# A change to a kernel

A Trainium2 kernel in raw Bass. Each change is traced through the code before it is run; then its result is given, and at the end why.

## The inputs

From the reference program:

~~~python
kernel_name = 'mk_seq_postln_d2_jaxref_r8_0aea3e'
~~~

The reference program's inputs, by name, type and shape:

~~~text
L0_attn_x: float32 [16, 512, 128]
L0_attn_Wqkv: float32 [384, 128]
L0_attn_Wproj: float32 [128, 128]
L0_attn_bproj: float32 [128]
L0_ffn_gate_w: float32 [8, 128]
L0_ffn_gate_b: float32 [8]
L0_ffn_expert_w: float32 [8, 128, 128]
L0_ffn_expert_b: float32 [8, 128]
L1_attn_Wkqv: float32 [16, 128, 264]
L1_attn_bkqv: float32 [16, 264]
L1_attn_Wp: float32 [128, 128]
L1_attn_bp: float32 [128]
L1_ffn_centroid: float32 [8, 128]
L1_ffn_Wg: float32 [8, 128, 342]
L1_ffn_bg: float32 [8, 342]
L1_ffn_W1: float32 [8, 128, 342]
L1_ffn_b1: float32 [8, 342]
L1_ffn_W2: float32 [8, 342, 128]
L1_ffn_b2: float32 [8, 128]
~~~

## The kernel

This version passes the check below. Parts that the changes do not touch are left out, as marked.

~~~python
from contextlib import ExitStack
import concourse.bass as bass
from concourse import mybir
ALU = mybir.AluOpType
ACT = mybir.ActivationFunctionType
F32 = mybir.dt.float32
BF16 = mybir.dt.bfloat16
F16 = mybir.dt.float16
U32 = mybir.dt.uint32
I32 = mybir.dt.int32
AX_X = mybir.AxisListType.X
P = 128
H = 16
DH = P // H
# ... lines 15 to 20 stand in the diff
def wait_alone(eng, semaphore, count, passed):
    eng.wait_ge(semaphore, count)
    eng.sem_inc(passed, 1)
# ... lines 24 to 33 left out
        self.listed_tiles = 2 * self.tiles + E
        assert self.chunk * self.chunks == hidden and self.blocks == 4
def layer0(nc, sh, xT_in, wqkv, wproj, bproj, gate_w, gate_b, expert_w, expert_b, wv1, wqT, wkT, bq, keep):
# ... lines 37 to 43 stand in the diff
            return ctx.enter_context(nc.sbuf_tensor(name, shape, dt))
        def pb(name):
            return ctx.enter_context(nc.psum_tensor(name, [P, 4 * P], F32))
        def sem(name):
            sems.append(nc.alloc_semaphore(name))
            return sems[-1]
# ... lines 50 to 52 left out
        gatew_sb = sb("gatew_sb", [P, E])
        gateb_sb = sb("gateb_sb", [1, 2 * E])
        expw_sb = sb("expw_sb", [P, E * P])
# ... lines 56 to 62 stand in the diff
        xres = [sb(f"xres{j}", [P, 2 * P]) for j in range(2)]
        kv = [sb(f"kv{j}", [P, 2 * 2 * P]) for j in range(2)]
        qk_prod = sb("qk_prod", [P, 2 * HH * DH])
        pv_prod = sb("pv_prod", [P, 2 * HH * DH])
        score_max = sb("score_max", [P, 2 * H])
        shifted = sb("shifted", [P, 2 * HH])
        exps = sb("exps", [P, 2 * HH])
        exp_sum, exp_rec = sb("exp_sum", [P, 2 * H]), sb("exp_rec", [P, 2 * H])
        probs = sb("probs", [P, 2 * HH])
        attnT = sb("attnT", [P, 2 * P])
        stats1, mv1, var1 = sb("stats1", [P, 12]), sb("mv1", [P, 4]), sb("var1", [P, 2])
# ... lines 74 to 82 stand in the diff
        r2T = sb("r2T", [P, 2 * P])
        stats2, mv2, var2 = sb("stats2", [P, 12]), sb("mv2", [P, 4]), sb("var2", [P, 2])
        mean2, rstd2, shift2 = sb("mean2", [P, 2]), sb("rstd2", [P, 2]), sb("shift2", [P, 2])
# ... lines 86 to 90 left out
        ps_front = pb("ps_front0")
        ps_tail = pb("ps_tail")
        ps_y = [pb(f"ps_y{i}") for i in range(2)]
# ... lines 94 to 101 stand in the diff
        consts_made, passed, sp_passed = sem("consts_made"), sem("passed"), sem("sp_passed")
        pool_passed = sem("pool_passed")
        ident_zeroed = sem("ident_zeroed")
# ... lines 105 to 112 left out
        pv_multiplied, pv_summed = sem("pv_multiplied"), sem("pv_summed")
# ... lines 114 to 116 left out
        probs_ready, oT_sb, r1_ps = sem("probs_ready"), sem("oT_sb"), sem("r1_ps")
        stats1_made, moments1, var1_ready, rstd1_made, shift1_ready = (
            sem("stats1_made"), sem("moments1"), sem("var1_ready"), sem("rstd1_made"), sem("shift1_ready"))
# ... lines 120 to 125 stand in the diff
            sem("stats2_made"), sem("moments2"), sem("var2_ready"), sem("rstd2_made"), sem("shift2_ready"))
# ... lines 127 to 133 stand in the diff
            for s in range(5):
                one(s)
            with eng.Fori(2, NP // 2 - 1) as u:
# ... lines 137 to 140 left out
        def before(u, j, k):
            return u + (j - k) // 2, (j - k) % 2
        def first(u, j, s):
            return isinstance(u, int) and 2 * u + j == s
        v_heads = v_all[:, :].rearrange("p (b h k c) -> p b h k c", h=H, k=sh.blocks, c=DH + 1)
        def tile(t, a, n=P):
            return t[:, a * n:(a + 1) * n]
        with nc.Block() as block:
            @block.sync
            def _(sp):
                def load(u, j):
                    s = 2 * u + j
                    when(sp, qkv_ps, 2 * (s - 1))
                    sp.sem_inc(sp_passed, 1)
                    sp.dma_start(xT[j][:, :], xT_in[:, bass.ds(s * 2 * P, 2 * P)]).then_inc(xT_loaded[j], 16)
                def load_residual(u, j):
                    s = 2 * u + j
                    when(sp, r1_ps, s - 1)
                    sp.sem_inc(sp_passed, 1)
# ... lines 160 to 183 left out
            @block.gpsimd
            def _(pool):
                pool.memset(ident[:, :], 0.0).then_inc(ident_zeroed, 1)
# ... lines 187 to 194 stand in the diff
                pool.memset(v_all[:, :], 1.0).then_inc(v_set, 1)
                pool.wait_ge(consts_made, 5)
                def by_head(t):
                    return t[:, :].rearrange("p (h g) -> p h g", g=H)
# ... lines 199 to 218 stand in the diff
                    s = 2 * u + j
                    wait_alone(pool, moments1, 2 * (s + 1), pool_passed)
                    when(pool, x1_ready, 2 * s)
                    pool.tensor_tensor(var1[:, :], pairs(mv1)[:, :, 1], eps_pair[:, :], ALU.add)\
                        .then_inc(var1_ready, 1)
                    pool.tensor_scalar(mean1[:, :], pairs(mv1)[:, :, 0], -1.0, 0.0, ALU.mult, ALU.add)\
# ... lines 225 to 229 left out
                    pool.tensor_tensor(shift1[:, :], mean1[:, :], rstd1[:, :], ALU.mult).then_inc(shift1_ready, 1)
                def inverse2(u, j):
                    s = 2 * u + j
                    wait_alone(pool, moments2, 2 * (s + 1), pool_passed)
                    when(pool, x2_ready, 2 * s)
                    pool.tensor_tensor(var2[:, :], pairs(mv2)[:, :, 1], eps_pair[:, :], ALU.add)\
                        .then_inc(var2_ready, 1)
                    pool.tensor_scalar(mean2[:, :], pairs(mv2)[:, :, 0], -1.0, 0.0, ALU.mult, ALU.add)\
# ... lines 238 to 242 left out
                    pool.tensor_tensor(shift2[:, :], mean2[:, :], rstd2[:, :], ALU.mult).then_inc(shift2_ready, 1)
                def bias_residual(u, j):
                    s = 2 * u + j
                    pool.wait_ge(xres_loaded[j], 16 * (u + 1))
                    pool.sem_inc(pool_passed, 1)
                    pool.tensor_tensor(xres[j][:, :], xres[j][:, :], bproj_sb[:, :].to_broadcast([P, 2 * P]), ALU.add)\
                        .then_inc(xres_biased, 1)
                def step(u, j, part):
                    if part[3]:
# ... lines 252 to 259 stand in the diff
                        bias_residual(u, j)
                pool.wait_ge(weights_in, 16 * NWEIGHTS)
                steps(pool, step)
            @block.tensor
            def _(pe):
# ... lines 265 to 275 left out
                def qkv_products(u, j, a):
                    s = 2 * u + j
                    pe.wait_ge(xT_loaded[j], 16 * (u + 1))
                    when(pe, qk_multiplied, 2 * (s - 1) + a + 1)
                    pe.matmul(ps_qkv[a][:, 0:3 * P], tile(xT[j], a), wqkv_sb[:, :], start=True,
# ... lines 281 to 292 stand in the diff
                def project(u, j):
                    s = 2 * u + j
                    pe.wait_ge(oT_sb, s + 1)
# ... lines 296 to 313 left out
                def four_experts(u, j, a, half):
# ... lines 315 to 317 left out
                    when(pe, gated_ready, 4 * s + 2 * a + half - 1)
                    pe.matmul(ps_y[half][:, :], tile(x1T, a), expw_sb[:, half * 4 * P:(half + 1) * 4 * P],
                              start=True, stop=True).then_inc(experts_ps, 1)
                def logits(u, j):
                    s = 2 * u + j
                    pe.wait_ge(x1T_sb, s + 1)
                    pe.matmul(ps_logits, ones[0:1, 0:P], gateb_sb[:, :], start=True, stop=False)
                    for a in range(2):
                        mm = pe.matmul(tile(ps_logits, a, E), tile(x1T, a), gatew_sb[:, :], start=False, stop=(a == 1))
                    mm.then_inc(logits_ps, 1)
                def turn_gates(u, j):
# ... lines 329 to 331 left out
                    for a in range(2):
                        mm = pe.transpose(tile(ps_gT, a), tile(gates, a, E), ident[:, :])
# ... lines 334 to 401 left out
                pe.wait_ge(consts_made, 5)
                pe.wait_ge(weights_in, 16 * NWEIGHTS)
                steps(pe, step)
            @block.scalar
# ... lines 406 to 412 stand in the diff
                    s = 2 * u + j
                    act.wait_ge(pv_summed, 2 * (s + 1))
                    when(act, r1_ps, s)
                    act.copy(attnT[:, :], ps_oT).then_inc(oT_sb, 1)
                def exponentials(u, j):
                    s = 2 * u + j
                    when(act, probs_ready, s)
                    for a in range(2):
                        act.wait_ge(scores_shifted, 2 * s + a + 1)
                        act.activation(tile(exps, a, HH), tile(shifted, a, HH), ACT.Exp, scale=0.125)\
                           .then_inc(exps_ready, 1)
                def norm1(u, j):
# ... lines 425 to 427 left out
                    for a in range(2):
                        act.activation(tile(x1[j], a), tile(ps_r1, a), ACT.Identity, bias=shift1[:, a:a + 1],
# ... lines 430 to 435 left out
                def gate_exp(u, j):
                    s = 2 * u + j
                    for a in range(2):
# ... lines 439 to 444 stand in the diff
                    when(act, r2T_ps, 2 * (s - 1) + a + 1)
                    act.wait_ge(experts_ps, 4 * s + 2 * a + half + 1)
                    for e in range(4 * half, 4 * half + 4):
                        last = act.activation(tile(gated[a], e), tile(ps_y[half], e % 4), ACT.Copy,
                                              scale=gates[:, a * E + e:a * E + e + 1])
# ... lines 450 to 460 left out
                def norm2(u, j):
# ... lines 462 to 464 left out
                    for a in range(2):
                        act.activation(tile(x2[j], a), tile(ps_r2, a), ACT.Identity, bias=shift2[:, a:a + 1],
# ... lines 467 to 473 left out
                def copy_v(u, j):
# ... lines 475 to 478 left out
                    for a in range(2):
                        act.copy(v_heads[:, bass.ds(u, 1), :, 2 * j + a:2 * j + a + 1, 0:DH]
                                 .rearrange("p b h k c -> p (b h k) c"),
                                 tile(ps_v, a).rearrange("p (h c) -> p h c", h=H)).then_inc(v_sb, 1)
                def copy_matrices():
# ... lines 484 to 487 left out
                    act.mul(mb_all[:, :], ps_m[0][:, 0:H], SCALE).then_inc(mb_sb, 1)
# ... lines 489 to 525 left out
            def _(dve):
                dve.wait_ge(consts_made, 5)
                def by_head(t, n=H):
                    return t.rearrange("p (h g) -> p h g", g=n)
                def moments_1(u, j):
# ... lines 531 to 533 left out
                    dve.sem_inc(passed, 1)
# ... lines 535 to 537 left out
                    for a in range(2):
                        wait_alone(dve, stats1_made, 2 * s + a + 1, passed)
                        dve.bn_aggr(tile(mv1, a, 2), tile(stats1, a, 6)).then_inc(moments1, 1)
                def moments_2(u, j):
# ... lines 542 to 544 left out
                    dve.sem_inc(passed, 1)
# ... lines 546 to 548 left out
                    for a in range(2):
                        wait_alone(dve, stats2_made, 2 * s + a + 1, passed)
                        dve.bn_aggr(tile(mv2, a, 2), tile(stats2, a, 6)).then_inc(moments2, 1)
                def qk_products(u, j, a):
# ... lines 553 to 555 left out
                    dve.tensor_tensor(
                        tile(qk_prod, a, HH * DH).rearrange("p (h g d) -> p h g d", h=H, g=H),
                        ps_qkv[a][:, 0:P].rearrange("p (h d) -> p h d", h=H).unsqueeze(2)
                        .to_broadcast([P, H, H, DH]),
                        kv[j][:, 2 * a * P:(2 * a + 1) * P].rearrange("p (g d) -> p g d", g=H)
                        .unsqueeze(1).to_broadcast([P, H, H, DH]), ALU.mult).then_inc(qk_multiplied, 1)
                def gate(u, j):
                    s = 2 * u + j
                    base = GATE_STEPS * s
                    dve.wait_ge(logits_ps, s + 1)
                    when(dve, gates_ready, s)
# ... lines 567 to 601 stand in the diff
                    dve.wait_ge(qk_multiplied, 2 * (s + 1))
                    when(dve, scores_shifted, 2 * s)
                    when(dve, r2T_sb, s - 2)
                    dve.tensor_reduce(ps_scores[:, :], by_head(qk_prod[:, :], DH), AX_X, ALU.add)\
                       .then_inc(scores_summed, 1)
                def find_max(u, j):
                    s = 2 * u + j
                    dve.wait_ge(scores_summed, s + 1)
                    dve.tensor_reduce(score_max[:, :], by_head(ps_scores[:, :]), AX_X, ALU.max).then_inc(max_found, 1)
                def shift_scores(u, j):
# ... lines 612 to 614 left out
                    for a in range(2):
                        dve.tensor_tensor(by_head(tile(shifted, a, HH)), by_head(tile(ps_scores, a, HH)),
                                          tile(score_max, a, H).unsqueeze(2).to_broadcast([P, H, H]),
                                          ALU.subtract).then_inc(scores_shifted, 1)
                def exp_sums(u, j):
                    s = 2 * u + j
                    when(dve, recips_ready, s)
                    for a in range(2):
                        dve.wait_ge(exps_ready, 2 * s + a + 1)
                        dve.tensor_reduce(tile(exp_sum, a, H), by_head(tile(exps, a, HH)), AX_X, ALU.add)\
                           .then_inc(exps_summed, 1)
                def exp_recips(u, j):
# ... lines 627 to 629 left out
                    dve.reciprocal(exp_rec[:, :], exp_sum[:, :]).then_inc(recips_ready, 1)
# ... lines 631 to 662 left out
def earlier(u, j, p, stride=2):
# ... lines 664 to 666 left out
def attention1(nc, sh, wp, wpT, bp, bv1, cT, keep, routing, expert_loads):
    xT_all, v_all, ident, m_all, mb_all = keep
    rows_dram, tile_expert, tile_row = routing
    S, B, NG = sh.seq, sh.blocks, sh.batches
# ... lines 671 to 673 left out
    PV = DH + 1
    PARTS = 3
    RAISE = 2.0 ** 15
    SCALE = float(P) ** -0.5
    with ExitStack() as ctx:
        def sb(name, shape, dt=F32):
            return ctx.enter_context(nc.sbuf_tensor(name, shape, dt))
        def sem(name):
            return ctx.enter_context(nc.semaphore(name))
# ... lines 683 to 685 left out
        probs = [sb(f"p{i}", [P, (i + 1) * P]) for i in range(B)]
# ... lines 687 to 702 left out
        saT, x2T, bias = sb("saT", [P, S]), sb("r_x2T", [P, S]), sb("r_bias", [P, 1])
# ... lines 704 to 713 left out
        half, dist = sb("r_half", [P, 2 * B]), sb("r_dist", [P, 2 * B])
# ... lines 715 to 718 left out
        top, top_idx, top_idxf = sb("r_top", [P, B * 8]), sb("r_top_idx", [P, B * 8], U32), sb("r_top_idxf", [P, B * 8])
        iota = sb("r_iota", [P, 2 * B * E])
        picked, picked16 = sb("r_picked", [P, 2 * B * E]), sb("picked16", [P, (B + 1) * E], BF16)
        before16, ones16 = sb("before16", [P, P], BF16), sb("ones16", [P, P], BF16)
        list_base, base = sb("list_base", [P, E]), sb("base", [P, E])
        place, masked = sb("place", [P, B * E]), sb("masked", [P, 2 * B * E])
        slot, slot_idx = sb("slot", [P, 2 * B]), sb("slot_idx", [P, 2 * B], U32)
        ids = [sb(f"ids{r}", [P, NT], U32) for r in range(2)]
# ... lines 727 to 747 left out
        sp_passed, pool_passed, act_passed = sem("r_sp_passed"), sem("r_pool_passed"), sem("r_act_passed")
# ... lines 749 to 753 left out
        consts_zeroed, consts_made = sem("b_consts_zeroed"), sem("b_consts_made")
# ... lines 755 to 762 left out
        passed, passed_dve = sem("b_passed"), sem("b_passed_dve")
# ... lines 764 to 778 left out
        def before(b, h, n):
            return (b + (h - n) // H, (h - n) % H)
# ... lines 781 to 786 left out
        sa_heads = sa[:, :].rearrange("p (i h c) -> p h i c", h=H, c=DH)
        def ps_half(g, a):
            return ps_s3 if g == NG - 1 and a == 1 else ps_r
        with nc.Block() as block:
# ... lines 791 to 810 left out
            def _(pool):
                pool.memset(mask[:, :], 0.0).then_inc(consts_zeroed, 1)
                pool.wait_ge(consts_zeroed, 1)
                pool.affine_select(out=mask[:, 3 * P:4 * P], in_=mask[:, 3 * P:4 * P], compare_op=ALU.is_ge,
                                   fill=MASKED, base=0, pattern=[[-1, P]], channel_multiplier=1)\
                    .then_inc(consts_made, 1)
                def split_values(b, h):
# ... lines 818 to 823 left out
                    pool.sem_inc(passed, 1)
                    pool.tensor_copy(parts[:, :, 0, :], values).then_inc(v_parts_ready, 1)
                    wait_alone(pool, v_parts_ready, 3 * k + 1, passed)
                    pool.tensor_tensor(rest, values, parts[:, :, 0, :], ALU.subtract).then_inc(v_rest_step, 1)
                    wait_alone(pool, v_rest_step, k + 1, passed)
# ... lines 829 to 832 left out
                def bias_x2T(g):
                    pool.wait_ge(c_ready, 5)
                    when(pool, proj_ps, 2 * g)
                    pool.sem_inc(pool_passed, 1)
                    pool.tensor_tensor(x2T[:, :], xT_all[:, bass.ds(g * S, S)], bias[:, :].to_broadcast([P, S]), ALU.add)\
                        .then_inc(x2T_sb, 1)
                def inverse(g, a):
# ... lines 840 to 843 left out
                    pool.tensor_tensor(var[a][:, :], moment[:, :, 1], eps_pair[:, :], ALU.add).then_inc(inverse_step, 1)
                    pool.tensor_scalar(negm[a][:, :], moment[:, :, 0], -1.0, 0.0, ALU.mult, ALU.add)\
                        .then_inc(inverse_step, 1)
                    pool.tensor_scalar(var_d[a][:, :], moment[:, :, 1], float(P), 0.0, ALU.mult, ALU.add)\
# ... lines 848 to 851 left out
                    pool.tensor_scalar(half_rstd[a][:, :], rstd[a][:, :], 0.5, 0.0, ALU.mult, ALU.add)\
                        .then_inc(inverse_step, 1)
                    pool.tensor_tensor(rstd_sq[a][:, :], rstd[a][:, :], rstd[a][:, :], ALU.mult)\
                        .then_inc(inverse_step, 1)
                    pool.wait_ge(inverse_step, count + 5)
                    pool.tensor_tensor(shift[a][:, :], negm[a][:, :], half_rstd[a][:, :], ALU.mult)\
                        .then_inc(inverse_step, 1)
                    pool.wait_ge(inverse_step, count + 6)
                    pool.tensor_tensor(norm_sq[a][:, :], var_d[a][:, :], rstd_sq[a][:, :], ALU.mult)\
                        .then_inc(inverse_step, 1)
                    pool.wait_ge(inverse_step, count + 8)
                    pool.tensor_tensor(blk(added, a, 2 * E).rearrange("p (i c) -> p i c", c=E),
                                       csq[:, :].unsqueeze(1).to_broadcast([P, 2, E]),
                                       norm_sq[a][:, :].unsqueeze(2).to_broadcast([P, 2, E]), ALU.add)\
                        .then_inc(inverse_step, 1)
                def distances(g):
                    wait_alone(pool, pick_step, PICK * g + 2 + B, pool_passed)
                    pool.tensor_tensor(by_tile(dist, 2), by_tile(top, 8)[:, :, 0:2], by_tile(half, 2), ALU.pow)\
# ... lines 870 to 872 left out
                    pool.sem_inc(pool_passed, 1)
                    pool.tensor_tensor(wdiff[:, :], by_tile(dist, 2)[:, :, 1], by_tile(dist, 2)[:, :, 0], ALU.subtract)\
                        .then_inc(wdiff_step, 1)
                def denominators(g):
                    pool.wait_ge(wexp_ready, g + 1)
                    when(pool, weight_ready, 2 * g)
                    pool.sem_inc(pool_passed, 1)
                    pool.tensor_scalar(wden[:, :], wexp[:, :], 1.0, 0.0, ALU.add, ALU.add).then_inc(wden_ready, 1)
                def second_weights(g):
                    pool.wait_ge(weight_ready, 2 * g + 1)
                    when(pool, scattered, 16 * 2 * B * g)
                    pool.sem_inc(pool_passed, 1)
                    pool.tensor_tensor(by_tile(rows[1], ROW)[:, :, P], wexp[:, :], by_tile(rows[0], ROW)[:, :, P],
                                       ALU.mult).then_inc(weight_ready, 1)
                def make_rows(g):
                    wait_alone(pool, normed, B * (g + 1), pool_passed)
                    when(pool, scattered, 16 * 2 * B * g)
                    pool.sem_inc(pool_passed, 1)
                    pool.tensor_copy(by_tile(rows[1], ROW)[:, :, 0:P], by_tile(rows[0], ROW)[:, :, 0:P])\
                        .then_inc(rows_ready, 1)
                    for r in range(2):
                        pool.tensor_copy(by_tile(rows[r], ROW)[:, :, P + 1].bitcast(U32), ids[r][:, bass.ds(g * B, B)])\
                            .then_inc(rows_ready, 1)
                def scatter(g, places):
                    pool.wait_ge(slots_ready, g + 1)
                    wait_alone(pool, rows_ready, 3 * (g + 1), pool_passed)
                    wait_alone(pool, weight_ready, 2 * (g + 1), pool_passed)
# ... lines 900 to 932 left out
                pool.iota(iota[:, :], pattern=[[0, 2 * B], [1, E]], base=0, channel_multiplier=0,
                          allow_small_or_imprecise_dtypes=True).then_inc(r_made, 1)
                for r in range(2):
                    pool.iota(ids[r][:, :], pattern=[[2 * P, NT]], base=r, channel_multiplier=2)\
# ... lines 937 to 940 left out
                pool.memset(half[:, :], 0.5).then_inc(r_made, 1)
# ... lines 942 to 944 left out
                pool.memset(filler[:, P + 1:ROW].bitcast(U32), NOWHERE).then_inc(r_begun, 1)
                pool.wait_ge(r_begun, 3)
                pool.affine_select(out=before16[:, :], in_=ones16[:, :], compare_op=ALU.is_ge, fill=0.0,
                                   base=-1, pattern=[[1, P]], channel_multiplier=-1).then_inc(r_made, 1)
                pool.tensor_copy(id_c[:, 0:P], ident[:, :]).then_inc(r_made, 1)
                pool.wait_ge(r_made, 1)
                pool.tensor_scalar(list_base[:, :], iota[:, 0:E], float(LIST), 0.0, ALU.mult, ALU.add)\
                    .then_inc(r_made, 1)
                pool.iota(number[:, :], pattern=[[1, TILES]], base=0, channel_multiplier=0,
                          allow_small_or_imprecise_dtypes=True).then_inc(r_begun, 1)
# ... lines 955 to 959 left out
            def _(pe):
# ... lines 961 to 975 left out
                def turn(b, h, g):
# ... lines 977 to 984 left out
                    for i in groups[g]:
                        pe.wait_ge(probs_ready[i], k + 1)
                        at = group_of[i][1]
                        for n in range(i + 1):
                            mm = pe.transpose(ps_t[g][:, at + n * P:at + (n + 1) * P], probs[i][:, n * P:(n + 1) * P],
# ... lines 990 to 1079 left out
            def _(act):
                def copy_queries(b, h):
# ... lines 1082 to 1085 left out
                    act.activation(qm[j][:, :], ps_qm[:, :], ACT.Identity,
                                   bias=mb_all[:, h:h + 1], scale=SCALE).then_inc(qm_sb, 1)
                def exponentials(b, h, i):
# ... lines 1089 to 1094 left out
                    act.activation(probs[i][:, :], ps_s[i], ACT.Exp,
                                   bias=neg_max[:, i:i + 1], scale=-1.0).then_inc(probs_ready[i], 1)
# ... lines 1097 to 1122 left out
                def norm3(g, a):
# ... lines 1124 to 1128 left out
                    act.sem_inc(act_passed, 1)
                    for i in range(2):
                        act.activation(blk(rows[0], 2 * a + i, ROW)[:, 0:P], blk(ps_half(g, a), i, WD)[:, 0:P], ACT.Identity,
                                       bias=shift[a][:, i:i + 1], scale=half_rstd[a][:, i:i + 1]).then_inc(normed, 1)
                def exponential_of_distance(g):
                    act.wait_ge(wdiff_step, 2 * (g + 1))
                    when(act, weight_ready, 2 * g)
                    act.sem_inc(act_passed, 1)
                    act.activation(wexp[:, :], wdiff[:, :], ACT.Exp).then_inc(wexp_ready, 1)
# ... lines 1138 to 1149 left out
            def _(dve):
                dve.wait_ge(consts_made, 1)
                def mask_and_max(b, h, i):
# ... lines 1153 to 1156 left out
                    dve.tensor_tensor_reduce(out=ps_s[i], in0=ps_s[i], in1=mask[:, S - n:S],
                                             scale=-1.0, scalar=3e38, op0=ALU.add, op1=ALU.min,
                                             accum_out=neg_max[:, i:i + 1]).then_inc(max_ready[i], 1)
                def take_rest(b, h, g):
# ... lines 1161 to 1164 left out
                    dve.scalar_tensor_tensor(out=restT[j][g][:, :], in0=ps_t[g][:, 0:width[g]], scalar=RAISE,
                                             in1=leadT[j][g][:, :], op0=ALU.mult, op1=ALU.subtract)\
                       .then_inc(rest_ready[g], 1)
                sums = out_sum[:, :].rearrange("p (i c) -> p i c", c=PV)
                def sum_parts(b, h):
# ... lines 1170 to 1173 left out
                    dve.tensor_reduce(sums, out_ps.rearrange("p i (s c) -> p i c s", s=PARTS), AX_X, ALU.add)\
                       .then_inc(out_summed, 1)
                def invert_sums(b, h):
# ... lines 1177 to 1180 left out
                    dve.reciprocal(recip[:, :], sums[:, :, DH]).then_inc(recips_ready, 1)
                def normalise(b, h):
# ... lines 1183 to 1186 left out
                    dve.tensor_tensor(sa_heads[:, h, :, :],
                                      sums[:, :, 0:DH], recip[:, :].unsqueeze(2).to_broadcast([P, B, DH]),
                                      ALU.mult).then_inc(out_ready, 1)
# ... lines 1190 to 1216 left out
                def square_centroids():
                    dve.wait_ge(route_in, 16 * 5)
                    dve.wait_ge(r_made, CONSTS)
                    dve.tensor_tensor(cT_sq[:, :], cT_sb[:, :], cT_sb[:, :], ALU.mult).then_inc(c_squared, 1)
                def sums_of_centroids():
                    dve.wait_ge(c_sums_ps, 1)
                    dve.tensor_tensor(cT_off[:, :], ps_r[:, 0:E], cT_sb[:, :], ALU.subtract).then_inc(c_ready, 1)
                    dve.tensor_scalar(csq[:, :], ps_r[:, E:2 * E], float(P), None, ALU.mult).then_inc(c_ready, 1)
                    dve.tensor_tensor(bias[:, :], ps_r[:, 2 * E:2 * E + 1], bp_sb[:, :], ALU.add).then_inc(c_ready, 1)
                    dve.tensor_copy(base[:, :], list_base[:, :]).then_inc(c_ready, 1)
                    dve.wait_ge(c_ready, 4)
                    dve.tensor_scalar(id_c[:, P:WD], cT_off[:, :], 2.0, None, ALU.mult).then_inc(c_ready, 1)
# ... lines 1229 to 1239 left out
                def scale(g, a):
                    n = 2 * g + a
                    dve.wait_ge(inverse_step, INVERSE * n + 4)
                    dve.tensor_tensor(blk(scaled, a, 2 * E).rearrange("p (i c) -> p i c", c=E), pair(ps_half(g, a))[:, :, P:WD],
                                      rstd[a][:, :].unsqueeze(2).to_broadcast([P, 2, E]), ALU.mult)\
                       .then_inc(scaled_ready, 1)
                def square_distances(g):
# ... lines 1247 to 1249 left out
                    dve.sem_inc(passed_dve, 1)
                    dve.tensor_tensor(raw_dist2[:, :], scaled[:, :], added[:, :], ALU.add).then_inc(pick_step, 1)
                    dve.wait_ge(pick_step, PICK * g + 1)
                    dve.tensor_scalar(dist2[:, :], raw_dist2[:, :], 1e-12, None, ALU.max).then_inc(pick_step, 1)
                def find_tops(g):
                    dve.wait_ge(pick_step, PICK * g + 2)
                    when(dve, wdiff_step, 2 * g)
                    dve.sem_inc(passed_dve, 1)
                    for i in range(B):
                        dve.max(blk(top, i, 8), blk(dist2, i, E)).then_inc(pick_step, 1)
                def find_indices(g):
                    wait_alone(dve, pick_step, PICK * g + 2 + B, passed_dve)
                    for i in range(B):
                        dve.max_index(blk(top_idx, i, 8), blk(top, i, 8), blk(dist2, i, E)).then_inc(pick_step, 1)
                def pick(g):
                    dve.wait_ge(pick_step, PICK * g + 2 + 2 * B)
                    dve.tensor_copy(top_idxf[:, :], top_idx[:, :]).then_inc(pick_step, 1)
                    dve.wait_ge(pick_step, PICK * g + 3 + 2 * B)
                    when(dve, place_step, PLACE * g)
                    dve.sem_inc(passed_dve, 1)
                    by_rank = [P, 2, B, E]
                    dve.tensor_tensor(picked[:, :].rearrange("p (r i e) -> p r i e", r=2, e=E),
                                      iota[:, :].rearrange("p (r i e) -> p r i e", r=2, e=E),
                                      by_tile(top_idxf, 8)[:, :, 0:2].rearrange("p i r -> p r i").unsqueeze(3)
                                      .to_broadcast(by_rank), ALU.is_equal).then_inc(pick_step, 1)
                    dve.wait_ge(pick_step, PICK * (g + 1))
                    when(dve, place_ps, g)
                    dve.sem_inc(passed_dve, 1)
                    dve.tensor_tensor(picked16[:, E:(B + 1) * E], blk(picked, 0, B * E), blk(picked, 1, B * E), ALU.add)\
                       .then_inc(picked_ready, 1)
                def find_places(g):
                    dve.wait_ge(place_ps, g + 1)
                    when(dve, place_step, PLACE * g)
                    dve.sem_inc(passed_dve, 1)
# ... lines 1284 to 1294 left out
                    dve.tensor_reduce(slot[:, :], by_tile(masked, E), AX_X, ALU.add).then_inc(place_step, 1)
                    dve.wait_ge(place_step, PLACE * (g + 1))
                    when(dve, scattered, 16 * 2 * B * g)
                    dve.sem_inc(passed_dve, 1)
                    dve.tensor_copy(slot_idx[:, :], slot[:, :]).then_inc(slots_ready, 1)
                def first_weights(g):
                    dve.wait_ge(wden_ready, g + 1)
                    when(dve, scattered, 16 * 2 * B * g)
                    dve.sem_inc(passed_dve, 1)
                    dve.reciprocal(by_tile(rows[0], ROW)[:, :, P], wden[:, :]).then_inc(weight_ready, 1)
# ... lines 1305 to 1327 left out
                dve.tensor_copy(pad_row[:, :], base[0:1, :]).then_inc(pads_ready, 1)
                count, tiles, end, jump = (t_f[:, n * E:(n + 1) * E] for n in range(4))
                one = t_f[:, 4 * E:5 * E]
                dve.tensor_tensor(count, base[0:1, :], list_base[0:1, :], ALU.subtract).then_inc(table_step, 1)
                dve.memset(one, 1.0).then_inc(table_step, 1)
                dve.wait_ge(table_step, 2)
                dve.tensor_scalar(t_i[:, 0:E], count, float(P - 1), None, ALU.add).then_inc(table_step, 1)
# ... lines 1335 to 1340 left out
                dve.tensor_tensor_scan(end, one, tiles, 0.0, ALU.mult, ALU.add).then_inc(table_step, 1)
                dve.tensor_scalar(jump, tiles, float(-P), float(LIST), ALU.mult, ALU.add).then_inc(table_step, 1)
                dve.wait_ge(table_step, 7)
                by_expert = passed_end[:, :].rearrange("p (e n) -> p e n", e=E)
                dve.tensor_tensor(by_expert, number[:, :].unsqueeze(1).to_broadcast([1, E, TILES]),
                                  end.unsqueeze(2).to_broadcast([1, E, TILES]), ALU.is_ge).then_inc(table_step, 1)
                dve.wait_ge(table_step, 8)
                dve.tensor_tensor(end_terms[:, :].rearrange("p (e n) -> p e n", e=E), by_expert,
                                  jump.unsqueeze(2).to_broadcast([1, E, TILES]), ALU.mult).then_inc(table_step, 1)
# ... lines 1350 to 1357 left out
                dve.scalar_tensor_tensor(out=row_f, in0=number[:, :], scalar=float(P), in1=moved, op0=ALU.mult,
                                         op1=ALU.add).then_inc(table_step, 1)
                dve.wait_ge(table_step, 13)
                dve.tensor_copy(tile_row[:, :], row_f).then_inc(table_step, 1)
def experts1(nc, sh, weights, ident, routing, results):
# ... lines 1363 to 1367 left out
    with ExitStack() as ctx:
        def sb(name, shape, dt=F32):
            return ctx.enter_context(nc.sbuf_tensor(name, shape, dt))
        def sem(name):
            return ctx.enter_context(nc.semaphore(name))
# ... lines 1373 to 1393 left out
        sp_passed, pool_passed, dve_passed = sem("e_sp_passed"), sem("e_pool_passed"), sem("e_dve_passed")
# ... lines 1395 to 1404 left out
        with nc.Block() as block:
            @block.sync
            def _(sp):
                def load(u, r):
# ... lines 1409 to 1411 left out
                    sp.sem_inc(sp_passed, 1)
                    when(sp, xT_ps, n - R + 1)
                    sp.sem_inc(sp_passed, 1)
# ... lines 1415 to 1418 left out
            def _(pool):
                def send(u, r):
                    n = R * u + r
                    wait_alone(pool, y_sb, n + 1, pool_passed)
# ... lines 1423 to 1514 left out
            def _(dve):
                def copy_weights(u, r, e):
# ... lines 1517 to 1520 left out
                    dve.sem_inc(dve_passed, 1)
                    dve.tensor_copy(wide[r % W][:, 0:HALF], wide_sb[:, bass.ds(e * WIDE, HALF)]).then_inc(wide_ready, 1)
                def multiply(u, r):
# ... lines 1524 to 1527 left out
                    for c in range(C):
                        wait_alone(dve, silu_ready, C * n + c + 1, dve_passed)
                        dve.scalar_tensor_tensor(
                            out=hid[j][0:CH, c * P:(c + 1) * P], in0=ps_u[j][0:CH, c * P:(c + 1) * P],
                            scalar=wide[r % W][0:CH, HALF + HID + c:HALF + HID + c + 1],
                            in1=silu[j][:, c * P:(c + 1) * P], op0=ALU.add, op1=ALU.mult).then_inc(hid_ready, 1)
                def finish(u, r):
# ... lines 1535 to 1537 left out
                    dve.sem_inc(dve_passed, 1)
                    dve.scalar_tensor_tensor(out=row_out[r][:, :], in0=ps_y[r % 2][:, 0:P],
                                             scalar=row_in[r][:, P:P + 1], in1=row_in[r][:, 0:P],
                                             op0=ALU.mult, op1=ALU.add).then_inc(y_sb, 1)
# ... lines 1542 to 1553 left out
def combine1(nc, sh, results, out):
    B, S, NG = sh.blocks, sh.seq, sh.batches
    with ExitStack() as ctx:
        def sb(name, shape, dt=F32):
            return ctx.enter_context(nc.sbuf_tensor(name, shape, dt))
        def sem(name):
            return ctx.enter_context(nc.semaphore(name))
# ... lines 1561 to 1578 left out
        with nc.Block() as block:
# ... lines 1580 to 1601 left out
            def _(pool):
# ... lines 1603 to 1605 left out
                for g in range(NG):
# ... lines 1607 to 1609 left out
                    pool.tensor_tensor(var[:, :], moment[:, :, 1], eps_block[:, :], ALU.add).then_inc(inverse_step, 1)
# ... lines 1611 to 1616 left out
                    pool.tensor_tensor(shift[j][:, :], negm[:, :], rstd[j][:, :], ALU.mult).then_inc(inverse_step, 1)
# ... lines 1618 to 1628 left out
            def _(dve):
                def add_ranks(g):
# ... lines 1631 to 1633 left out
                    dve.tensor_tensor(r4[g % SUMS][:, :].rearrange("p (i d) -> p i d", d=P),
                                      ranks[:, 0], ranks[:, 1], ALU.add).then_inc(r4_ready, 1)
# ... lines 1636 to 1651 left out
def two_layers(nc, sh, xT, wqkv, wproj, bproj, gate_w, gate_b, expert_w, expert_b, wqT, wkT, bq, wv1, bv1,
               wp, wpT, bp, cT, wide, w2, out):
    with ExitStack() as ctx:
        def sb(name, shape):
            return ctx.enter_context(nc.sbuf_tensor(name, shape, F32))
# ... lines 1657 to 1663 left out
        with ExitStack() as three_stages:
# ... lines 1665 to 1667 left out
            mb_all = three_stages.enter_context(nc.sbuf_tensor("mb_all", [P, H], F32))
# ... lines 1669 to 1677 left out
def laid_out(i):
# ... lines 1679 to 1685 left out
    half = hidden + hidden // chunk
# ... lines 1687 to 1733 left out
~~~

## The check

Each version is built for the chip and then run in the instruction-level simulator with its race detector on. The run must end, and the outputs must be finite and agree with the reference within bounds. A version can fail by a data race, a semaphore race, a deadlock, NaN or inf, wrong values, a read of memory that it has not written, or a refusal by the build. The simulator fills memory that was never written with NaN and refuses most reads of bytes that still belong to an earlier tile.

## Change 1, to the kernel above

~~~diff
--- before.py
+++ after.py
@@ -15,6 +15,7 @@
 E = 8
 EPS = 1e-5
 MASKED = -1e30
+MARK = 3.4e38
 def when(eng, semaphore, count):
     if not isinstance(count, int) or count > 0:
         eng.wait_ge(semaphore, count)
@@ -37,7 +38,7 @@
     xT_all, v_all, ident, ones, m_all, mb_all = keep
     SCALE = float(P) ** -0.5
     NP = sh.tiles // 2
-    HH = H * H
+    HH, HALF_G = H * H, H // 2
     sems = []
     with ExitStack() as ctx:
         def sb(name, shape, dt=F32):
@@ -56,7 +57,6 @@
         expb_sb = sb("expb_sb", [E, P])
         wv1_sb = sb("wv1_sb", [P, P])
         wq, wk, bq_sb = sb("wq_sb", [P, H * P]), sb("wk_sb", [P, H * P]), sb("bq_sb", [P, H])
-        iota = sb("iota", [P, 2 * E * 2])
         minus_half = sb("minus_half", [P, 2])
         eps_pair = sb("eps_pair", [P, 2])
         xT = [sb(f"xT{j}", [P, 2 * P]) for j in range(2)]
@@ -74,9 +74,10 @@
         mean1, rstd1, shift1 = sb("mean1", [P, 2]), sb("rstd1", [P, 2]), sb("shift1", [P, 2])
         x1 = [sb(f"x1_{j}", [P, 2 * P]) for j in range(2)]
         x1T = sb("x1T", [P, 2 * P])
-        top, top_idx = sb("top", [P, 16]), sb("top_idx", [P, 16], U32)
-        gexp = sb("gexp", [P, 2])
-        picked, weighted = sb("picked", [P, 2 * E * 2]), sb("weighted", [P, 2 * E * 2])
+        top, two_tops, neg_top = sb("top", [P, 16]), sb("two_tops", [P, 16]), sb("neg_top", [P, 2])
+        gexp, logit_exp, logits_sb = sb("gexp", [P, 2]), sb("logit_exp", [P, 2 * E]), sb("logits_sb", [P, 2 * E])
+        marked, weighted = sb("marked", [P, 2 * E]), sb("weighted", [P, 2 * E])
+        gate_den, gate_rec = sb("gate_den", [P, 2]), sb("gate_rec", [P, 2])
         gates = sb("gates", [P, 2 * E])
         gatesT = sb("gatesT", [E, 2 * P])
         gated = [sb(f"gated{a}", [P, E * P]) for a in range(2)]
@@ -94,8 +95,6 @@
         ps_m = (ps_y[0], ps_y[1], ps_tail, ps_front)
         ps_oT, ps_x1T = ps_turn[:, 0:2 * P], ps_turn[:, 2 * P:4 * P]
         ps_r1, ps_logits = ps_front[:, 0:2 * P], ps_front[:, 3 * P:3 * P + 2 * E]
-        ps_idxf = ps_front[:, 3 * P + 16:3 * P + 32]
-        ps_gden, ps_gw = ps_front[:, 3 * P + 32:3 * P + 34], ps_front[:, 3 * P + 36:3 * P + 40]
         ps_gT = ps_turn[0:E, 2 * P:4 * P]
         ps_r2T, ps_v = ps_scores[:, 0:2 * P], ps_turn[:, 0:2 * P]
         ps_x2T, ps_r2 = ps_tail[:, 2 * P:4 * P], ps_tail[:, 0:2 * P]
@@ -120,6 +119,8 @@
         x1_ready, x1T_ps, x1T_sb, logits_ps = sem("x1_ready"), sem("x1T_ps"), sem("x1T_sb"), sem("logits_ps")
         tops_found, gate_step, gate_exp_ready, gates_ready = (
             sem("tops_found"), sem("gate_step"), sem("gate_exp_ready"), sem("gates_ready"))
+        neg_top_ready, logit_exp_ready = sem("neg_top_ready"), sem("logit_exp_ready")
+        logits_sb_ready, act_passed = sem("logits_sb_ready"), sem("act_passed")
         gT_ps, gT_sb = sem("gT_ps"), sem("gT_sb")
         r2T_ps, r2T_sb, r2_ps = sem("r2T_ps"), sem("r2T_sb"), sem("r2_ps")
         stats2_made, moments2, var2_ready, rstd2_made, shift2_ready = (
@@ -127,7 +128,7 @@
         x2_ready, x2T_ps, x2T_sb, v_ps, v_sb = (
             sem("x2_ready"), sem("x2T_ps"), sem("x2T_sb"), sem("v_ps"), sem("v_sb"))
         NWEIGHTS = 7
-        GATE_STEPS = 8
+        GATE_STEPS = 6
         def steps(eng, step):
             def one(s):
                 step(s // 2, s % 2, tuple(0 <= s + 1 - n < NP for n in range(6)))
@@ -187,8 +188,7 @@
                 pool.memset(ones[:, :], 1.0).then_inc(consts_made, 1)
                 pool.memset(minus_half[:, :], -0.5).then_inc(consts_made, 1)
                 pool.memset(eps_pair[:, :], EPS).then_inc(consts_made, 1)
-                pool.iota(iota[:, :], pattern=[[0, 2], [1, E], [0, 2]], base=0, channel_multiplier=0,
-                          allow_small_or_imprecise_dtypes=True).then_inc(consts_made, 1)
+                pool.memset(two_tops[:, :], MARK).then_inc(consts_made, 1)
                 pool.wait_ge(ident_zeroed, 1)
                 pool.affine_select(out=ident[:, :], in_=ident[:, :], compare_op=ALU.not_equal, fill=1.0,
                                    base=0, pattern=[[-1, P]], channel_multiplier=1).then_inc(consts_made, 1)
@@ -199,20 +199,23 @@
                 def normalise(u, j):
                     s = 2 * u + j
                     pool.wait_ge(recips_ready, s + 1)
-                    when(pool, pv_multiplied, 2 * s)
+                    when(pool, pv_multiplied, 4 * s)
                     pool.tensor_tensor(by_head(probs), by_head(exps),
                                        exp_rec[:, :].unsqueeze(2).to_broadcast([P, 2 * H, H]),
                                        ALU.mult).then_inc(probs_ready, 1)
-                def pv_products(u, j, a):
+                def pv_products(u, j, a, half):
                     s = 2 * u + j
                     pool.wait_ge(probs_ready, s + 1)
-                    when(pool, pv_summed, 2 * (s - 1) + a + 1)
+                    if half == 0:
+                        when(pool, pv_summed, 2 * (s - 1) + a + 1)
+                        pool.sem_inc(pool_passed, 1)
                     pool.tensor_tensor(
-                        tile(pv_prod, a, HH * DH).rearrange("p (g h d) -> p g h d", g=H, d=DH),
-                        tile(probs, a, HH).rearrange("p (h g) -> p g h", h=H).unsqueeze(3)
-                        .to_broadcast([P, H, H, DH]),
-                        kv[j][:, (2 * a + 1) * P:(2 * a + 2) * P].rearrange("p (g d) -> p g d", d=DH)
-                        .unsqueeze(2).to_broadcast([P, H, H, DH]), ALU.mult).then_inc(pv_multiplied, 1)
+                        tile(pv_prod, 2 * a + half, HALF_G * P).rearrange("p (g h d) -> p g h d", g=HALF_G, d=DH),
+                        tile(probs, a, HH).rearrange("p (h g) -> p g h", h=H)[:, half * HALF_G:(half + 1) * HALF_G]
+                        .unsqueeze(3).to_broadcast([P, HALF_G, H, DH]),
+                        kv[j][:, (2 * a + 1) * P + half * HALF_G * DH:(2 * a + 1) * P + (half + 1) * HALF_G * DH]
+                        .rearrange("p (g d) -> p g d", d=DH)
+                        .unsqueeze(2).to_broadcast([P, HALF_G, H, DH]), ALU.mult).then_inc(pv_multiplied, 1)
                 def pairs(t):
                     return t[:, :].rearrange("p (a c) -> p a c", c=2)
                 def inverse1(u, j):
@@ -252,8 +255,9 @@
                         inverse1(*before(u, j, 2))
                     if part[2]:
                         normalise(*before(u, j, 1))
-                        pv_products(*before(u, j, 1), 0)
-                        pv_products(*before(u, j, 1), 1)
+                        for a in range(2):
+                            for half in range(2):
+                                pv_products(*before(u, j, 1), a, half)
                     if part[4]:
                         inverse2(*before(u, j, 3))
                     if part[1]:
@@ -281,12 +285,14 @@
                               stop=True).then_inc(qkv_ps, 1)
                 def sum_heads(u, j, a):
                     s = 2 * u + j
-                    pe.wait_ge(pv_multiplied, 2 * s + a + 1)
+                    pe.wait_ge(pv_multiplied, 4 * s + 2 * a + 1)
                     if a == 0:
                         when(pe, oT_sb, s)
                         when(pe, x1T_sb, s)
                         when(pe, v_sb, 2 * (s - 2))
                     for g in range(H):
+                        if g == HALF_G:
+                            pe.wait_ge(pv_multiplied, 4 * s + 2 * a + 2)
                         mm = pe.matmul(tile(ps_oT, a), tile(pv_prod, a * H + g), ident[:, :],
                                        start=(g == 0), stop=(g == H - 1), is_transpose=True)
                     mm.then_inc(pv_summed, 1)
@@ -406,7 +412,7 @@
             def _(act):
                 def copy_kv(u, j, a):
                     s = 2 * u + j
-                    when(act, pv_multiplied, 2 * (s - 2) + a + 1)
+                    when(act, pv_multiplied, 4 * (s - 2) + 2 * a + 2)
                     act.wait_ge(qkv_ps, 2 * s + a + 1)
                     act.copy(tile(kv[j], a, 2 * P), ps_qkv[a][:, P:3 * P]).then_inc(kv_sb, 1)
                 def copy_oT(u, j):
@@ -439,6 +445,14 @@
                         act.wait_ge(tops_found, 2 * s + a + 1)
                         act.activation(gexp[:, a:a + 1], top[:, 8 * a:8 * a + 1], ACT.Exp, scale=-1.0,
                                        bias=top[:, 8 * a + 1:8 * a + 2]).then_inc(gate_exp_ready, 1)
+                    act.mul(neg_top[:, :], top[:, :].rearrange("p (a c) -> p a c", c=8)[:, :, 0], -1.0)\
+                       .then_inc(neg_top_ready, 1)
+                    act.wait_ge(logits_sb_ready, s + 1)
+                    act.sem_inc(act_passed, 1)
+                    act.wait_ge(neg_top_ready, s + 1)
+                    for a in range(2):
+                        act.activation(tile(logit_exp, a, E), tile(logits_sb, a, E), ACT.Exp,
+                                       bias=neg_top[:, a:a + 1]).then_inc(logit_exp_ready, 1)
                 def apply_gates(u, j, a, half):
                     s = 2 * u + j
                     act.wait_ge(gates_ready, s + 1)
@@ -567,35 +581,30 @@
                     dve.sem_inc(passed, 1)
                     for a in range(2):
                         dve.max(tile(top, a, 8), tile(ps_logits, a, E)).then_inc(tops_found, 1)
-                    wait_alone(dve, tops_found, 2 * (s + 1), passed)
-                    for a in range(2):
-                        dve.max_index(tile(top_idx, a, 8), tile(top, a, 8), tile(ps_logits, a, E))\
+                    dve.tensor_copy(logits_sb[:, :], ps_logits).then_inc(logits_sb_ready, 1)
+                    dve.wait_ge(tops_found, 2 * (s + 1))
+                    dve.tensor_copy(two_tops[:, :].rearrange("p (a c) -> p a c", c=8)[:, :, 0:2],
+                                    top[:, :].rearrange("p (a c) -> p a c", c=8)[:, :, 0:2]).then_inc(gate_step, 1)
+                    dve.wait_ge(gate_exp_ready, 2 * (s + 1))
+                    dve.tensor_scalar(gate_den[:, :], gexp[:, :], 1.0, None, ALU.add).then_inc(gate_step, 1)
+                    wait_alone(dve, gate_step, base + 1, passed)
+                    for a in range(2):
+                        dve.match_replace(tile(marked, a, E), tile(two_tops, a, 8), tile(ps_logits, a, E), MARK)\
                            .then_inc(gate_step, 1)
                     dve.wait_ge(gate_step, base + 2)
-                    dve.tensor_copy(ps_idxf, top_idx[:, :]).then_inc(gate_step, 1)
-                    dve.wait_ge(gate_exp_ready, 2 * (s + 1))
-                    dve.tensor_scalar(ps_gden, gexp[:, :], 1.0, None, ALU.add).then_inc(gate_step, 1)
-                    dve.wait_ge(gate_step, base + 3)
-                    index = ps_idxf.rearrange("p (a c) -> p a c", c=8)[:, :, 0:2]
-                    by_rank = [P, 2, E, 2]
-                    dve.tensor_tensor(picked[:, :].rearrange("p (a e r) -> p a e r", a=2, r=2),
-                                      iota[:, :].rearrange("p (a e r) -> p a e r", a=2, r=2),
-                                      index.unsqueeze(2).to_broadcast(by_rank), ALU.is_equal).then_inc(gate_step, 1)
+                    dve.reciprocal(gate_rec[:, :], gate_den[:, :]).then_inc(gate_step, 1)
+                    dve.wait_ge(logit_exp_ready, 2 * (s + 1))
+                    dve.sem_inc(passed, 1)
                     dve.wait_ge(gate_step, base + 4)
-                    weights = ps_gw.rearrange("p (a r) -> p a r", r=2)
-                    dve.reciprocal(weights[:, :, 0], ps_gden).then_inc(gate_step, 1)
+                    dve.scalar_tensor_tensor(out=weighted[:, :], in0=marked[:, :], scalar=MARK, in1=logit_exp[:, :],
+                                             op0=ALU.is_equal, op1=ALU.mult).then_inc(gate_step, 1)
                     dve.wait_ge(gate_step, base + 6)
-                    dve.tensor_tensor(weights[:, :, 1], gexp[:, :], weights[:, :, 0], ALU.mult).then_inc(gate_step, 1)
-                    dve.wait_ge(gate_step, base + 7)
-                    dve.tensor_tensor(weighted[:, :].rearrange("p (a e r) -> p a e r", a=2, r=2),
-                                      picked[:, :].rearrange("p (a e r) -> p a e r", a=2, r=2),
-                                      weights.unsqueeze(2).to_broadcast(by_rank), ALU.mult).then_inc(gate_step, 1)
-                    dve.wait_ge(gate_step, base + 8)
                     when(dve, gT_ps, s)
                     when(dve, gated_ready, 4 * s)
                     dve.sem_inc(passed, 1)
-                    dve.tensor_reduce(gates[:, :].rearrange("p (a e) -> p a e", a=2),
-                                      weighted[:, :].rearrange("p (a e r) -> p a e r", a=2, r=2), AX_X, ALU.add)\
+                    dve.tensor_tensor(gates[:, :].rearrange("p (a e) -> p a e", a=2),
+                                      weighted[:, :].rearrange("p (a e) -> p a e", a=2),
+                                      gate_rec[:, :].unsqueeze(2).to_broadcast([P, 2, E]), ALU.mult)\
                        .then_inc(gates_ready, 1)
                 def qk_sums(u, j):
                     s = 2 * u + j
~~~

### Trace

1. The hunks in order.
- Adds `MARK = 3.4e38` and `HALF_G = 8`.
- Removes `iota`, `top_idx`, `picked`; adds `two_tops`, `neg_top`, `logit_exp`, `logits_sb`, `marked`, `gate_den`, `gate_rec`; `weighted` shrinks to [P, 16].
- Removes `ps_idxf`, `ps_gden`, `ps_gw` from bank `ps_front`.
- New semaphores `neg_top_ready`, `logit_exp_ready`, `logits_sb_ready`, `act_passed`; `GATE_STEPS` goes from 8 to 6.
- Pool: a memset of `two_tops` replaces the iota, still on `consts_made`.
- Pool: `pv_products` splits into halves; `pv_multiplied` rises 4 per step; waits in `normalise`, `sum_heads`, `copy_kv` are rescaled.
- ACT `gate_exp`: adds a `mul` into `neg_top` and two Exp into `logit_exp`.
- DVE `gate`: rewritten around `match_replace`; `gates` comes from a `tensor_tensor`.

2. `consts_made`. Increments: ones, minus_half, eps_pair, two_tops, affine_select, five in all. DVE waits `consts_made, 5` at its head, so the memset precedes the first DVE write and read of `two_tops`. `MARK` is below the fp32 maximum, about 3.4028e38, and stays finite.

3. Half products. `tile(pv_prod, 2a+half, 1024)` gives [0,1024) for (0,0) and [3072,4096) for (1,1), inside 2·256·8 = 4096. The view g=8, d=8 leaves h=16. PE reads `tile(pv_prod, 16a+g)` at 2048a+128g; the writer puts group 8·half+g' at 2048a+1024·half+128g', the same place. The `kv` slice for a=1, half=1 is [448,512), inside 512 columns.

4. `pv_multiplied` counts. Step s gives 4s+1..4s+4 in the order (0,0),(0,1),(1,0),(1,1). PE waits 4s+2a+1 before g=0 and 4s+2a+2 before g=8: 1,2,3,4 for s=0 and 21..24 for s=5. `normalise` waits 4s, the end of step s−1's reads of `probs`. `copy_kv` waits 4(s−2)+2a+2: for s=2, a=0 the value 2, both halves of step 0 on `kv[0]`; for s=1 the values −2 and 0 are skipped by `when`. No other wait on this semaphore is printed; lines left out cannot be checked.

5. Can half 1 overwrite `pv_prod` while PE reads step s−1? Only half 0 carries `when(pool, pv_summed, 2 * (s - 1) + a + 1)`, followed by `pool.sem_inc(pool_passed, 1)`. The wait then belongs to a sequencer instruction standing ahead of both halves, so neither is dispatched until it passes. `pv_summed` fires on the last of the 16 matmuls, and the Trainium skill ("TensorE: Matmul & The Clock Gate") states that matmuls finish in program order. Both halves are covered.

6. `gate_step` counts. Increments: `two_tops` copy (1), `gate_den` (2), two `match_replace` (3, 4), `reciprocal` (5), `scalar_tensor_tensor` (6). Six agrees with `GATE_STEPS = 6`; base is 0, 6, 12. The wait base+1 guards the read of `two_tops`, base+2 the read of `gate_den`, base+4 the read of `marked`, base+6 the reads of `weighted` and `gate_rec`. All increments come from DVE, in one in-order queue. In the next step every write of these buffers stands behind `when(dve, gates_ready, s)` and `dve.sem_inc(passed, 1)`, which closes the write-after-read cases on the same engine.

7. Does DVE overwrite `top` in step s+1 while ACT's new `mul` still reads it? ACT's Exp into `logit_exp` waits `neg_top_ready, s + 1`; DVE waits `logit_exp_ready, 2 * (s + 1)` before `weighted`; `gates_ready` follows base+6; the next `dve.max` waits `gates_ready`. The chain holds. The same chain orders the next copy into `logits_sb` after ACT's reads of it.

8. The `mul` has no wait of its own for `top`. It follows the a=1 activation, which carries `tops_found, 2s+2`. The Trainium skill ("PSUM — Partial Sum Buffer") states that the ScalarE queue is strict FIFO, so the `mul` starts only after that wait has passed. Its write of `neg_top` in step s+1 therefore follows `tops_found` of step s+1, which follows `gates_ready` of step s, which follows both Exp that read `neg_top`. The write of `logit_exp` in step s+1 waits `logits_sb_ready, s + 2`, issued behind the same `gates_ready` wait, after the read in `scalar_tensor_tensor` finished. `gexp` of step s+1 likewise follows the read by `gate_den`.

9. PSUM bank `ps_front`. ACT reads `logits_sb` in SBUF, so the change adds no second engine to the bank. DVE reads `ps_logits` in `max`, the new copy and `match_replace`, all behind `logits_ps, s + 1`. Can PE's next write of `ps_r1` or `ps_logits` overlap them? Before the change DVE touched this bank up to the `weighted` product, which read `ps_gw`. The last DVE access is now `match_replace`, finished by base+4, before `gates_ready`. The new copy has no wait from DVE itself, but ACT waits `logits_sb_ready` and DVE waits `logit_exp_ready`, so it also ends before `gates_ready`. The waits of `project` that guard the bank are left out. Had they named `gate_step` with a literal count, they would be stale; the diff touches none.

10. Deadlock? DVE issues `max`, `max` and the copy with no ACT wait ahead of them inside `gate`. ACT needs `tops_found` and `logits_sb_ready`, both issued by then, and produces `gate_exp_ready` and `logit_exp_ready` within the one function `gate_exp`. DVE already waited for `gate_exp_ready` there, and the added ACT work depends only on ACT itself and on earlier DVE work. No cycle forms.

11. First writes. `two_tops` columns 2..7 and 10..15 hold MARK from the memset and are never rewritten; columns 0:2 and 8:10 come from `top`. `marked`, `logits_sb`, `logit_exp`, `neg_top`, `gate_den`, `gate_rec` are each written whole before the first read.

12. Legality. `match_replace` takes values from SBUF, data from PSUM and writes SBUF, one PSUM input, 8 values against 8 elements. `scalar_tensor_tensor` and the final `tensor_tensor` have two SBUF inputs, both starting at partition 0. Pool touches SBUF only, with 4-dimensional patterns as before. The Trainium skill does not say how `match_replace` treats values that find no match; six of the eight values are MARK, which no logit equals. If one matched an element just replaced, it would write MARK over MARK.

13. Values. `marked` equals MARK at the two largest logits. `weighted` is exp(l − top0) there: 1 at the first, exp(top1 − top0) at the second, 0 elsewhere; all exponents are at most 0, so nothing overflows. `gexp` is exp(−top0 + top1). The gates are 1/(1+gexp) and gexp/(1+gexp), the old weights. The immediate and the written MARK are the same fp32 rounding, so `is_equal` matches.

14. Weighing. No printed line shows a fault: counts, ranges and values agree. The riskiest new access is half 1's write of `pv_prod` without its own wait, closed by `pool.sem_inc(pool_passed, 1)` behind the `pv_summed` wait; next is the unwaited `mul` on `top`, closed by the `tops_found` wait ahead of it in ACT's queue. The remaining risk lies in unseen waits and in `match_replace` with unmatched values. The version should pass.

Verdict before the run: it passes the check (chance of passing: 76 in 100).

### Result

The version passed the check. It also gave the right result on a Trainium2 chip.

## Why change 1 passed

A near version failed with a data race:

~~~text
PsumBankConflict: PSUM bank conflict (core 0): Activation READ(ps_front0) and the earlier DVE READ(ps_front0) both use PSUM bank 4, partitions 0-31, and nothing orders them: the earlier instruction is DVE instruction #29 and engine Activation is only synchronized with DVE instructions through #26.
Prior Instruction I-2373 : DVE MatchReplace out=[dt.float32@marked_set:[[16, 128], [1, 8]]] in=[dt.float32@two_tops_set:[[16, 128], [1, 8]], dt.float32@ps_front0_set+384:[[512, 128], [1, 8]]] imm_value=3.4e+38  update:S[gate_step]++1
[cut]
~~~

From that version to this one:

~~~diff
--- before.py
+++ after.py
@@ -76,5 +76,5 @@
         x1T = sb("x1T", [P, 2 * P])
         top, two_tops, neg_top = sb("top", [P, 16]), sb("two_tops", [P, 16]), sb("neg_top", [P, 2])
-        gexp, logit_exp = sb("gexp", [P, 2]), sb("logit_exp", [P, 2 * E])
+        gexp, logit_exp, logits_sb = sb("gexp", [P, 2]), sb("logit_exp", [P, 2 * E]), sb("logits_sb", [P, 2 * E])
         marked, weighted = sb("marked", [P, 2 * E]), sb("weighted", [P, 2 * E])
         gate_den, gate_rec = sb("gate_den", [P, 2]), sb("gate_rec", [P, 2])
@@ -121,4 +121,5 @@
             sem("tops_found"), sem("gate_step"), sem("gate_exp_ready"), sem("gates_ready"))
         neg_top_ready, logit_exp_ready = sem("neg_top_ready"), sem("logit_exp_ready")
+        logits_sb_ready, act_passed = sem("logits_sb_ready"), sem("act_passed")
         gT_ps, gT_sb = sem("gT_ps"), sem("gT_sb")
         r2T_ps, r2T_sb, r2_ps = sem("r2T_ps"), sem("r2T_sb"), sem("r2_ps")
@@ -447,7 +448,9 @@
                     act.mul(neg_top[:, :], top[:, :].rearrange("p (a c) -> p a c", c=8)[:, :, 0], -1.0)\
                        .then_inc(neg_top_ready, 1)
+                    act.wait_ge(logits_sb_ready, s + 1)
+                    act.sem_inc(act_passed, 1)
                     act.wait_ge(neg_top_ready, s + 1)
                     for a in range(2):
-                        act.activation(tile(logit_exp, a, E), tile(ps_logits, a, E), ACT.Exp,
+                        act.activation(tile(logit_exp, a, E), tile(logits_sb, a, E), ACT.Exp,
                                        bias=neg_top[:, a:a + 1]).then_inc(logit_exp_ready, 1)
                 def apply_gates(u, j, a, half):
@@ -579,4 +582,5 @@
                     for a in range(2):
                         dve.max(tile(top, a, 8), tile(ps_logits, a, E)).then_inc(tops_found, 1)
+                    dve.tensor_copy(logits_sb[:, :], ps_logits).then_inc(logits_sb_ready, 1)
                     dve.wait_ge(tops_found, 2 * (s + 1))
                     dve.tensor_copy(two_tops[:, :].rearrange("p (a c) -> p a c", c=8)[:, :, 0:2],
~~~

The riskiest place is bank `ps_front`. The new gate needs the logits on two engines at once: DVE for `match_replace`, ACT for the Exp into `logit_exp`. The Trainium skill ("PSUM — Partial Sum Buffer") states that two engines touching one bank and quadrant together collide, even when both only read. The message applies the same rule.

In the near version ACT's Exp read `tile(ps_logits, a, E)` directly. The message names an Activation read of `ps_front0` and DVE's `MatchReplace` I-2373, which reads `ps_front0_set+384`; 384 is `3 * P`, the start of `ps_logits`. The ACT instruction is likely that Exp. ACT's waits on `tops_found` covered only DVE's earlier instructions. DVE waits for `gate_exp_ready` before `match_replace`, but for `logit_exp_ready` only after it, so the two reads were unordered.

Here `dve.tensor_copy(logits_sb[:, :], ps_logits).then_inc(logits_sb_ready, 1)` moves the logits to SBUF. ACT waits `logits_sb_ready, s + 1` and reads `tile(logits_sb, a, E)`, so the gate's reads of the bank stay on DVE. The next copy into `logits_sb` stands behind `when(dve, gates_ready, s)`, which follows `logit_exp_ready`.

Before the change, ACT's `gate_exp` read only `top` and wrote `gexp`, both in SBUF.

The trace in hindsight. Step 9 decided it: ACT reads `logits_sb` in SBUF, so the gate adds no second engine to `ps_front`; the near version failed without that copy. The counts of steps 2 to 6 recount correctly: five on `consts_made`, four per step on `pv_multiplied`, six on `gate_step`. Steps 4 and 9 rested partly on left-out lines, the waits of `project` among them; the run raised no race there. Step 12 left open how `match_replace` treats the six `MARK` values; the simulator run and the chip run both gave the right result for these inputs.

To carry over. When a change gives ScalarE a new read of data that lies in a PSUM bank VectorE also reads, check that a semaphore orders the two engines' accesses to that bank, or that one of them reads an SBUF copy; two reads collide as well.
